# A change to a kernel

A Trainium2 kernel in raw Bass. Each change is traced through the code before it is run; then its result is given, and at the end why.

## The inputs

From the reference program:

~~~python
kernel_name = 'mk_gnn_preln_d1_gnn_r8_5683ff'
_drawn_inputs = setup_inputs
def setup_inputs(seed: int=0):
    np.random.seed(seed)
    _w = jnp.asarray
    def _rec_inputs():
        import jax
        import jax.numpy as jnp
        _gk = jax.random.key(seed)
        x = -8.776e-05 + 1 * jax.random.normal(jax.random.fold_in(_gk, 1), (1250, 512), jnp.float32)
        src = jax.random.randint(jax.random.fold_in(_gk, 2), (40000,), 0, 1250, jnp.int32)
        dst = jnp.minimum((1250 * jax.random.uniform(jax.random.fold_in(_gk, 3), (40000,)) ** 2.0).astype(jnp.int32), 9999)
        _o = jnp.argsort(dst, stable=True)
        src = src[_o]
        dst = dst[_o]
        return (x, src, dst)
    x, src, dst = _rec_inputs()
    def _L0_gnn_setup():
        import jax, jax.numpy as jnp
        import numpy as np
        N_NODES = 1250
        N_EDGES = 20000
        D_FEAT = 512
        OUT_CH = 512
        key = jax.random.key(seed)
        k1, k2, k3, k4 = jax.random.split(key, 4)
        x = jax.random.normal(k1, (N_NODES, D_FEAT), dtype=jnp.float32)
        edge_index = jax.random.randint(k2, (N_EDGES, 2), 0, N_NODES, dtype=jnp.int64)
        W = jax.random.normal(k3, (OUT_CH, 2 * D_FEAT), dtype=jnp.float32) / np.sqrt(2 * D_FEAT)
        b = jax.random.normal(k4, (OUT_CH,), dtype=jnp.float32) * 0.01
        return {'x': x, 'edge_index': edge_index, 'num_local_nodes': N_NODES, 'W': W, 'b': b}
    _L0_gnn_all = _L0_gnn_setup()
    _L0_gnn_in = {k: v for k, v in _L0_gnn_all.items() if k in ('W', 'b')}
    del _L0_gnn_all
    return {'x': x, 'src': src, 'dst': dst, 'L0_gnn_W': _L0_gnn_in['W'], 'L0_gnn_b': _L0_gnn_in['b']}
def setup_inputs(seed=0):
    import zlib
    import numpy as np
    out = dict(_drawn_inputs(seed))
    spreads = {}
    factors = {'L0_gnn_b': 4.142}
    for name, (base, spread) in spreads.items():
        noise = np.random.default_rng([zlib.crc32(name.encode()), seed]).standard_normal(out[name].shape)
        drawn = base * np.exp(spread * noise) if base else spread * noise
        out[name] = jnp.asarray(drawn.astype(out[name].dtype))
    for name, factor in factors.items():
        out[name] = (out[name] * factor).astype(out[name].dtype)
    return out
~~~

## The kernel

This version passes the check below.

~~~python
from contextlib import ExitStack
import concourse.bass as bass
from concourse import mybir
ALU = mybir.AluOpType
ACT = mybir.ActivationFunctionType
F32 = mybir.dt.float32
F16 = mybir.dt.float16
F32R = mybir.dt.float32r
I32 = mybir.dt.int32
P = 128
EPS = 1e-5
GROUP = 2
def bass_gnn_edge_messages(nc, x, src, dst, wt, bias, out):
    N, D = x.shape
    (E,) = src.shape
    KC = D // P
    NB = -(-N // P)
    LAST = N - (NB - 1) * P
    EP = max(p for p in range(1, P + 1) if E % p == 0)
    EC = E // EP
    GS = GROUP * P
    NG = (E + NB * (GS - 1)) // GS
    NT = NG * GROUP
    assert NT <= 512 and EC % NB == 0 and D == 512
    B = 8
    BATCHES = EC // B
    RB = 5
    EARLY = 2
    PAIRS = (NB - EARLY) // 2
    BPT = BATCHES // PAIRS
    FIRST = BPT // 4 * 2
    R = 8
    FROM_DRAM = (3, 7)
    SPREAD = [j for j in range(R) if j not in FROM_DRAM]
    RA = len(SPREAD)
    M4, U3 = 4, 3
    TURNS = NT // R
    assert (NB - EARLY) % 2 == 0 and BATCHES % PAIRS == 0 and BPT % RB == 0 and RA % (2 * U3) == 0
    v_rows = nc.dram_tensor("v_rows", [N, D], F32, kind="Internal").ap()
    u_rows = nc.dram_tensor("u_rows", [N, D], F32, kind="Internal").ap()
    with ExitStack() as ctx:
        def sb(name, shape, dt):
            return ctx.enter_context(nc.sbuf_tensor(name, shape, dt))
        def sem(name):
            return ctx.enter_context(nc.semaphore(name))
        bank = [ctx.enter_context(nc.psum_tensor(f"bank{i}", [P, 512], F32)) for i in range(8)]
        acc = sb("acc", [P, NB, D], F32)
        w_sb = sb("w_sb", [P, 2 * KC, D], F32)
        b_sb = sb("b_sb", [P, D], F32)
        iota1 = sb("iota1", [P, P], F32)
        iota16 = sb("iota16", [P, NT], F16)
        pcol = sb("pcol", [P, 1], F32)
        ident = sb("ident", [P, P], F32)
        earlier = sb("earlier", [P, P], F32)
        ones = sb("ones", [P, 512], F32)
        zeros = sb("zeros", [EP, P], F16)
        iota_b = sb("iota_b", [P, P, B], F16)
        group_no = sb("group_no", [P, NG], F32)
        eps_col = sb("eps_col", [P, 1], F32)
        src_i = sb("src_i", [EP, EC], I32)
        dst_i = sb("dst_i", [EP, EC], I32)
        tmp_i = sb("tmp_i", [EP, EC], I32)
        blk_i = sb("blk_i", [EP, EC], I32)
        blk_f = sb("blk_f", [EP, EC], F32)
        node1 = sb("node1", [EP, EC], F32)
        dst_h = sb("dst_h", [EP, EC], F16)
        cnt = sb("cnt", [EP, NB], F32)
        pos = sb("pos", [EP, EC], F32)
        pos_i = sb("pos_i", [EP, EC], I32)
        pos_hi_i = sb("pos_hi_i", [EP, EC], I32)
        pos_lo = sb("pos_lo", [EP, EC], F16)
        pos_hi = sb("pos_hi", [EP, EC], F32)
        tot_i = sb("tot_i", [P, NB], I32)
        ngr_i = sb("ngr_i", [P, NB], I32)
        ngr = sb("ngr", [P, NB], F32)
        g_end = sb("g_end", [P, NB], F32)
        g_start = sb("g_start", [P, NB], F32)
        off = sb("off", [P, NB], F32)
        gb_f = sb("gb_f", [P, NG], F32)
        gb_i = sb("gb_i", [1, NG], I32)
        stats = sb("stats", [P, NB, 6], F32)
        mv = sb("mv", [P, NB, 2], F32)
        std = sb("std", [P, NB], F32)
        rstd = sb("rstd", [P, NB], F32)
        nmr = sb("nmr", [P, NB], F32)
        h = sb("h", [P, 2, D], F32)
        hT = sb("hT", [P, 2, D], F32)
        v_out = sb("v_out", [P, 2, D], F32)
        u_f = sb("u_f", [P, 2, D], F32)
        u2 = sb("u2", [P, 2, NB, D], F32R)
        hot_lo = sb("hot_lo", [EP, RB, P, B], F16)
        hot_lo_d = sb("hot_lo_d", [EP, RB, P, B], F16)
        hot_lo_s = sb("hot_lo_s", [EP, RB, B, P], F16)
        slot_dst = sb("slot_dst", [P, NT + R], I32)
        slot_src = sb("slot_src", [P, NT + R], I32)
        slot_node1 = sb("slot_node1", [P, NT], F32)
        node0 = sb("node0", [P, NT], F32)
        window = sb("window", [P, R], I32)
        window_u = sb("window_u", [P, len(FROM_DRAM)], I32)
        hot = sb("hot", [P, R, P], F32)
        hotT = sb("hotT", [P, U3, P], F32R)
        rings = sb("rings", [P, R + RA + M4, D], F32)
        v_t, pre, msg = rings[:, 0:R, :], rings[:, R:R + RA, :], rings[:, R + RA:, :]
        flat = rings[0:EP].rearrange("p r d -> p (r d)")
        in_blk, running = (flat[:, n * NB * EC:(n + 1) * NB * EC].rearrange("p (b c) -> p b c", b=NB)
                           for n in range(2))
        hot_hi = flat.bitcast(F16)[:, 0:RB * B * NT].rearrange("p (m c t) -> p m c t", m=RB, c=B)
        place_d, place_s = bank[0], bank[1]
        ps_hT, ps_cnt = bank[2], bank[3]
        ps_u, ps_v = bank[4:6], bank[6:8]
        ps_spread = [bank[i] for i in (0, 1, 2)]
        ps_hotT = [bank[i] for i in (4, 5)]
        ps_agg = [bank[i] for i in (6, 7)]
        src_in, dst_in, b_in = sem("src_in"), sem("dst_in"), sem("b_in")
        w_in = [sem(f"w_in{i}") for i in range(2)]
        x_in = [sem(f"x_in{i}") for i in range(2)]
        rest_zero = sem("rest_zero")
        first_consts, consts = sem("first_consts"), sem("consts")
        masks = sem("masks")
        dve_step = sem("dve_step")
        counted, summed = sem("counted"), sem("summed")
        mv_ready, std_ready, norm_ready = sem("mv_ready"), sem("std_ready"), sem("norm_ready")
        h_ready, hT_done, hT_ready = sem("h_ready"), sem("hT_done"), sem("hT_ready")
        u_done, v_done = sem("u_done"), sem("v_done")
        u_biased, u_high, u_low = sem("u_biased"), sem("u_high"), sem("u_low")
        v_copied = sem("v_copied")
        v_stored = [sem(f"v_stored{i}") for i in range(2)]
        u_stored = [sem(f"u_stored{i}") for i in range(2)]
        room = sem("room")
        lo_ready, operands_d, operands_s = sem("lo_ready"), sem("operands_d"), sem("operands_s")
        tables, nodes_ready, src_table = sem("tables"), sem("nodes_ready"), sem("src_table")
        groups_ready = sem("groups_ready")
        window_ready = sem("window_ready")
        v_landed = [sem(f"v_landed{i}") for i in range(R)]
        uv_landed = [sem(f"uv_landed{i}") for i in range(len(FROM_DRAM))]
        hot_ready, hotT_done, hotT_ready = sem("hot_ready"), sem("hotT_done"), sem("hotT_ready")
        spread, pre_ready, msg_ready = sem("spread"), sem("pre_ready"), sem("msg_ready")
        slot_free = sem("slot_free")
        gathers_let = sem("gathers_let")
        summed_tiles, added = sem("summed_tiles"), sem("added")
        out_stored = sem("out_stored")
        def tile(i, j):
            return i * R + j
        def nth_spread(i, j):
            return (i + j // R) * RA + SPREAD.index(j % R)
        def is_spread(j):
            return j % R in SPREAD
        def exists(i, j):
            return not isinstance(i, int) or 0 <= tile(i, j) < NT
        def at_least(i, j, n):
            return not isinstance(i, int) or tile(i, j) >= n
        def turns(eng, step, steps):
            for j in range(R):
                step(0, j)
            with eng.Fori(1, TURNS) as i:
                for j in range(R):
                    step(i, j)
            for k in range(TURNS * R, steps):
                step(k // R, k % R)
        def is_block(g):
            return not isinstance(g, int) or g < NB
        def prepare_turns(eng, block_work, batch, ahead=False, between=None):
            def turn(o):
                for par in range(2):
                    own = range(FIRST) if par == 0 else range(FIRST, BPT)
                    if ahead:
                        block_work(o * 2 + EARLY + par, par, o)
                    for m in own:
                        batch(o * BPT + m, m % RB)
                        if m == own[1] and not ahead:
                            block_work(o * 2 + EARLY + par, par, o)
            with eng.Fori(0, PAIRS - 1) as o:
                turn(o)
            if between is not None:
                between()
            turn(PAIRS - 1)
        block = ctx.enter_context(nc.Block())
        @block.sync
        def _(sp):
            sp.dma_start(acc[:, 0:EARLY, :], x[0:EARLY * P, :].rearrange("(b p) d -> p b d", p=P)).then_inc(x_in[0], 16)
            sp.dma_start(src_i[:], src.rearrange("(p c) -> p c", p=EP)).then_inc(src_in, 16)
            for part in range(2):
                sp.dma_start(w_sb[:, part * KC:(part + 1) * KC, :],
                             wt[part * D:(part + 1) * D, :].rearrange("(c p) o -> p c o", p=P)).then_inc(w_in[part], 16)
            sp.dma_start(acc[:, EARLY:NB - 1, :],
                         x[EARLY * P:(NB - 1) * P, :].rearrange("(b p) d -> p b d", p=P)).then_inc(x_in[1], 16)
            sp.wait_ge(rest_zero, 1)
            sp.dma_start(acc[0:LAST, NB - 1, :], x[(NB - 1) * P:N, :]).then_inc(x_in[1], 16)
            sp.dma_start(dst_i[:], dst.rearrange("(p c) -> p c", p=EP)).then_inc(dst_in, 16)
            sp.dma_start(b_sb[:], bias.rearrange("(a d) -> a d", a=1).to_broadcast([P, D])).then_inc(b_in, 16)
            for g in range(NB):
                rows = P if g < NB - 1 else LAST
                sp.wait_ge(v_copied, g + 1)
                sp.dma_start(v_rows[g * P:g * P + rows, :], v_out[0:rows, g % 2, :]).then_inc(v_stored[g % 2], 16)
                sp.wait_ge(u_biased, g + 1)
                sp.dma_start(u_rows[g * P:g * P + rows, :], u_f[0:rows, g % 2, :]).then_inc(u_stored[g % 2], 16)
            sp.wait_ge(added, NG)
            sp.dma_start(out[0:(NB - 1) * P, :].rearrange("(b p) d -> p b d", p=P),
                         acc[:, 0:NB - 1, :]).then_inc(out_stored, 16)
            sp.dma_start(out[(NB - 1) * P:N, :], acc[0:LAST, NB - 1, :]).then_inc(out_stored, 16)
            sp.wait_ge(out_stored, 32)
        @block.gpsimd
        def _(pool):
            nc.gpsimd.iota(iota1[:], pattern=[[1, P]], base=1, channel_multiplier=0,
                           allow_small_or_imprecise_dtypes=True).then_inc(first_consts, 1)
            nc.gpsimd.iota(pcol[:], pattern=[[1, 1]], base=1, channel_multiplier=1,
                           allow_small_or_imprecise_dtypes=True).then_inc(first_consts, 1)
            nc.gpsimd.memset(acc[:, NB - 1, :], 0.0).then_inc(rest_zero, 1)
            nc.gpsimd.memset(zeros[:], 0.0).then_inc(consts, 1)
            nc.gpsimd.iota(iota16[:], pattern=[[1, NT]], base=0, channel_multiplier=0,
                           allow_small_or_imprecise_dtypes=True).then_inc(consts, 1)
            nc.gpsimd.iota(iota_b[:], pattern=[[1, P], [0, B]], base=0, channel_multiplier=0,
                           allow_small_or_imprecise_dtypes=True).then_inc(consts, 1)
            nc.gpsimd.iota(group_no[:], pattern=[[1, NG]], base=0, channel_multiplier=0,
                           allow_small_or_imprecise_dtypes=True).then_inc(consts, 1)
            for g in range(NB):
                pool.wait_ge(u_high, g + 1)
                nc.gpsimd.tensor_tensor(u2[:, 1, g, :], u_f[:, g % 2, :], u2[:, 0, g, :],
                                        ALU.subtract).then_inc(u_low, 1)
            for par in range(2):
                pool.wait_ge(v_stored[par], 16 * ((NB + 1 - par) // 2))
                pool.wait_ge(u_stored[par], 16 * ((NB + 1 - par) // 2))
            pool.wait_ge(window_ready, 1)
            def step(i, j):
                if exists(i, j):
                    if at_least(i, j, R):
                        pool.wait_ge(slot_free, tile(i, j) - R + 1)
                        pool.sem_inc(gathers_let, 1)
                    nc.gpsimd.indirect_dma_start(
                        out=v_t[:, j, :], out_offset=None, in_=v_rows,
                        in_offset=bass.IndirectOffsetOnAxis(ap=window[:, j:j + 1], axis=0),
                    ).then_inc(v_landed[j], 16)
                if not is_spread(j - 3) and exists(i, j - 3) and at_least(i, j - 3, 0):
                    jj = (j - 3) % R
                    n = FROM_DRAM.index(jj)
                    if not at_least(i, j - 3, R):
                        pool.wait_ge(window_ready, 2)
                    pool.wait_ge(v_landed[jj], 16 * (i + (j - 3) // R + 1))
                    pool.sem_inc(gathers_let, 1)
                    nc.gpsimd.indirect_dma_start(
                        out=v_t[:, jj, :], out_offset=None, in_=u_rows,
                        in_offset=bass.IndirectOffsetOnAxis(ap=window_u[:, n:n + 1], axis=0),
                        compute_op=ALU.add,
                    ).then_inc(uv_landed[n], 16)
            turns(pool, step, NT + 3)
        @block.vector
        def _(dve):
            chain = [0]
            def link(ins):
                chain[0] += 1
                ins.then_inc(dve_step, 1)
                dve.wait_ge(dve_step, chain[0])
            def statistics(first, last, part):
                dve.wait_ge(x_in[part], 16 if part == 0 else 32)
                for b in range(first, last):
                    rows = P if b < NB - 1 else LAST
                    ins = nc.vector.bn_stats(stats[0:rows, b, :], acc[0:rows, b, :])
                link(ins)
                for b in range(first, last):
                    rows = P if b < NB - 1 else LAST
                    ins = nc.vector.bn_aggr(mv[0:rows, b, :], stats[0:rows, b, :])
                ins.then_inc(mv_ready, 1)
            def norms(first, last, part):
                dve.wait_ge(std_ready, part + 1)
                link(nc.vector.reciprocal(rstd[:, first:last], std[:, first:last]))
                nc.vector.scalar_tensor_tensor(nmr[:, first:last], mv[:, first:last, 0], -1.0, rstd[:, first:last],
                                               ALU.mult, ALU.mult).then_inc(norm_ready, 1)
            nc.vector.memset(ones[:], 1.0)
            nc.vector.memset(eps_col[:], EPS)
            nc.vector.memset(mv[:, NB - 1, :], 0.0)
            nc.vector.memset(slot_dst[:, NT:NT + R], 0)
            nc.vector.memset(slot_src[:, NT:NT + R], 0)
            dve.wait_ge(first_consts, 2)
            nc.vector.tensor_scalar(ident[:], iota1[:], pcol[:], None, ALU.is_equal)
            nc.vector.tensor_scalar(earlier[:], iota1[:], pcol[:], None, ALU.is_gt).then_inc(masks, 1)
            statistics(0, EARLY, 0)
            dve.wait_ge(src_in, 16)
            nc.vector.tensor_scalar(blk_i[:], src_i[:], 7, None, ALU.arith_shift_right)
            link(nc.vector.tensor_scalar(tmp_i[:], src_i[:], P - 1, None, ALU.bitwise_and))
            norms(0, EARLY, 0)
            nc.vector.tensor_scalar(node1[:], tmp_i[:], 1.0, None, ALU.add)
            link(nc.vector.tensor_copy(blk_f[:], blk_i[:]))
            for b in range(NB):
                last = nc.vector.tensor_scalar(in_blk[:, b, :], blk_f[:], float(b), None, ALU.is_equal)
            link(last)
            for b in range(NB):
                last = nc.vector.tensor_tensor_scan(running[:, b, :], ones[0:EP, 0:EC], in_blk[:, b, :],
                                                    0.0, ALU.mult, ALU.add)
            link(last)
            nc.vector.tensor_copy(cnt[:], running[:, :, EC - 1]).then_inc(counted, 1)
            statistics(EARLY, NB, 1)
            dve.wait_ge(summed, 1)
            link(nc.vector.tensor_scalar(tot_i[:], ps_cnt[:, 16:16 + NB], float(GS - 1), None, ALU.add))
            link(nc.vector.tensor_scalar(ngr_i[:], tot_i[:], GS.bit_length() - 1, None, ALU.arith_shift_right))
            link(nc.vector.tensor_copy(ngr[:], ngr_i[:]))
            link(nc.vector.tensor_tensor_scan(g_end[:], ones[:, 0:NB], ngr[:], 0.0, ALU.mult, ALU.add))
            link(nc.vector.tensor_tensor(g_start[:], g_end[:], ngr[:], ALU.subtract))
            link(nc.vector.tensor_scalar(off[:], g_start[:], float(GS), -1.0, ALU.mult, ALU.add))
            link(nc.vector.tensor_tensor(off[0:EP, :], off[0:EP, :], ps_cnt[0:EP, 0:NB], ALU.add))
            for b in range(NB):
                last = nc.vector.scalar_tensor_tensor(running[:, b, :], running[:, b, :], off[0:EP, b:b + 1],
                                                      in_blk[:, b, :], ALU.add, ALU.mult)
            link(last)
            norms(EARLY, NB, 1)
            link(nc.vector.tensor_reduce(pos[:], running[:].rearrange("p b c -> p c b"),
                                         mybir.AxisListType.X, ALU.add))
            link(nc.vector.tensor_copy(pos_i[:], pos[:]))
            nc.vector.tensor_scalar(pos_hi_i[:], pos_i[:], 7, None, ALU.arith_shift_right)
            link(nc.vector.tensor_scalar(tmp_i[:], pos_i[:], P - 1, None, ALU.bitwise_and))
            nc.vector.tensor_copy(pos_lo[:], tmp_i[:])
            nc.vector.tensor_copy(pos_hi[:], pos_hi_i[:])
            dve.wait_ge(dst_in, 16)
            link(nc.vector.tensor_copy(dst_h[:], dst_i[:]))
            dve.wait_ge(b_in, 16)
            def bias_u(g, par, o):
                dve.wait_ge(u_done, g + 1)
                if o is not None:
                    dve.wait_ge(u_low, g - 1)
                    dve.wait_ge(u_stored[par], 16 * (o + 1))
                nc.vector.tensor_tensor(u_f[:, par, :], ps_u[par][:], b_sb[:], ALU.add).then_inc(u_biased, 1)
            bias_u(0, 0, None)
            bias_u(1, 1, None)
            dve.wait_ge(consts, 4)
            def group_blocks():
                link(nc.vector.tensor_scalar(gb_f[:], group_no[:], g_end[:, 0:1], None, ALU.is_ge))
                for b in range(1, NB - 1):
                    link(nc.vector.scalar_tensor_tensor(gb_f[:], group_no[:], g_end[:, b:b + 1], gb_f[:],
                                                        ALU.is_ge, ALU.add))
                nc.vector.tensor_copy(gb_i[:], gb_f[0:1, :]).then_inc(groups_ready, 1)
            def batch(m, par):
                dve.wait_ge(room, m + 1)
                cols = bass.ds(m * B, B)
                def over_slots(t):
                    return t[:, cols].rearrange("p (a c) -> p a c", a=1).to_broadcast([EP, P, B])
                nc.vector.tensor_tensor(hot_lo[:, par], iota_b[0:EP], over_slots(pos_lo),
                                        ALU.is_equal).then_inc(lo_ready, 1)
                for c in range(B):
                    nc.vector.tensor_scalar(hot_hi[:, par, c, :], iota16[0:EP, :], pos_hi[:, bass.ds(m * B + c, 1)],
                                            None, ALU.is_equal)
                dve.wait_ge(lo_ready, m + 1)
                nc.vector.tensor_tensor(hot_lo_d[:, par], hot_lo[:, par], over_slots(dst_h),
                                        ALU.mult).then_inc(operands_d, 1)
            prepare_turns(dve, bias_u, batch, between=group_blocks)
            dve.wait_ge(room, BATCHES + RB)
            nc.vector.tensor_copy(slot_dst[:, 0:NT], place_d[:, 0:NT]).then_inc(tables, 1)
            nc.vector.tensor_copy(slot_node1[:], place_s[:, 0:NT]).then_inc(nodes_ready, 1)
            dve.wait_ge(nodes_ready, 1)
            link(nc.vector.tensor_scalar(node0[:], slot_node1[:], -1.0, 0.0, ALU.add, ALU.max))
            nc.vector.scalar_tensor_tensor(
                slot_src[:, 0:NT].rearrange("p (g t) -> p g t", t=GROUP),
                gb_f[:].rearrange("p (g a) -> p g a", a=1).to_broadcast([P, NG, GROUP]), float(P),
                node0[:].rearrange("p (g t) -> p g t", t=GROUP), ALU.mult, ALU.add).then_inc(src_table, 1)
            def one_hot(i, j):
                if at_least(i, j, R):
                    dve.wait_ge(summed_tiles, tile(i, j) - R + 1)
                nc.vector.tensor_scalar(hot[:, j % R, :], iota1[:], slot_node1[:, bass.ds(tile(i, j), 1)], None,
                                        ALU.is_equal).then_inc(hot_ready, 1)
            for j in range(3):
                one_hot(0, j)
            def step(i, j):
                if is_spread(j) and exists(i, j):
                    n = SPREAD.index(j)
                    dve.wait_ge(v_landed[j], 16 * (i + 1))
                    dve.wait_ge(spread, nth_spread(i, j) + 1)
                    nc.vector.tensor_tensor(pre[:, n, :], v_t[:, j, :], ps_spread[n % U3][:],
                                            ALU.add).then_inc(pre_ready, 1)
                if exists(i, j + 3):
                    one_hot(i, j + 3)
                if j % GROUP == 0 and at_least(i, j, 2 * GROUP):
                    s = i * (R // GROUP) + (j // GROUP - 2)
                    dve.wait_ge(summed_tiles, s * GROUP + GROUP)
                    if at_least(i, j, 2 * GROUP + 1):
                        dve.wait_ge(added, s)
                    b = dve.value_load(gb_i[0:1, bass.ds(s, 1)], min_val=0, max_val=NB - 1)
                    a = acc[:, bass.ds(b, 1), :].rearrange("p a d -> p (a d)")
                    nc.vector.tensor_tensor(a, a, ps_agg[(j // GROUP) % 2][:], ALU.add).then_inc(added, 1)
            turns(dve, step, NT + 3)
        @block.scalar
        def _(act):
            def normalize(g, par):
                nc.scalar.activation(h[:, par, :], acc[:, bass.ds(g, 1), :].rearrange("p a d -> p (a d)"),
                                     ACT.Relu, bias=nmr[:, bass.ds(g, 1)],
                                     scale=rstd[:, bass.ds(g, 1)]).then_inc(h_ready, 1)
            def turned_h(g, par):
                act.wait_ge(hT_done, g + 1)
                nc.scalar.copy(hT[:, par, :], ps_hT[:]).then_inc(hT_ready, 1)
            def parts(g, par, o):
                act.wait_ge(v_done, g + 1)
                if o is not None:
                    act.wait_ge(v_stored[par], 16 * (o + 1))
                nc.scalar.copy(v_out[:, par, :], ps_v[par][:]).then_inc(v_copied, 1)
                act.wait_ge(u_biased, g + 1)
                nc.scalar.copy(u2[:, 0, bass.ds(g, 1), :].rearrange("p a d -> p (a d)"),
                               u_f[:, par, :]).then_inc(u_high, 1)
            act.wait_ge(mv_ready, 1)
            nc.scalar.activation(std[:, 0:EARLY], mv[:, 0:EARLY, 1], ACT.Sqrt, bias=eps_col[:]).then_inc(std_ready, 1)
            act.wait_ge(norm_ready, 1)
            for g in range(EARLY):
                normalize(g, g)
            turned_h(0, 0)
            turned_h(1, 1)
            act.wait_ge(mv_ready, 2)
            nc.scalar.activation(std[:, EARLY:NB], mv[:, EARLY:NB, 1], ACT.Sqrt,
                                 bias=eps_col[:]).then_inc(std_ready, 1)
            act.wait_ge(norm_ready, 2)
            normalize(2, 0)
            normalize(3, 1)
            act.wait_ge(v_done, 1)
            turned_h(2, 0)
            parts(0, 0, None)
            parts(1, 1, None)
            def block_work(g, par, o):
                parts(g, par, o)
                if is_block(g + 1):
                    turned_h(g + 1, 1 - par)
                if is_block(g + 2):
                    normalize(g + 2, par)
            def batch(m, par):
                act.wait_ge(lo_ready, m + 1)
                for c in range(B):
                    ins = nc.scalar.activation(hot_lo_s[:, par, c, :], hot_lo[:, par, :, c], ACT.Copy,
                                               scale=node1[:, bass.ds(m * B + c, 1)])
                ins.then_inc(operands_s, 1)
            prepare_turns(act, block_work, batch)
            act.wait_ge(tables, 1)
            nc.scalar.copy(window[:], slot_dst[:, 0:R]).then_inc(window_ready, 1)
            act.wait_ge(src_table, 1)
            for n, j in enumerate(FROM_DRAM):
                ins = nc.scalar.copy(window_u[:, n:n + 1], slot_src[:, j:j + 1])
            ins.then_inc(window_ready, 1)
            def turned(i, j):
                n = SPREAD.index(j % R)
                act.wait_ge(hotT_done, nth_spread(i, j) + 1)
                nc.scalar.copy(hotT[:, n % U3, :], ps_hotT[n % 2][:, 0:P]).then_inc(hotT_ready, 1)
            turned(0, 0)
            def step(i, j):
                if is_spread(j + 1) and exists(i, j + 1):
                    turned(i, j + 1)
                if is_spread(j):
                    act.wait_ge(pre_ready, nth_spread(i, j) + 1)
                    taken = pre[:, SPREAD.index(j), :]
                else:
                    act.wait_ge(uv_landed[FROM_DRAM.index(j)], 16 * (i + 1))
                    taken = v_t[:, j, :]
                if at_least(i, j, M4):
                    act.wait_ge(summed_tiles, tile(i, j) - M4 + 1)
                nc.scalar.activation(msg[:, j % M4, :], taken, ACT.Relu).then_inc(msg_ready, 1)
                if not is_spread(j):
                    n = FROM_DRAM.index(j)
                    nc.scalar.copy(window_u[:, n:n + 1], slot_src[:, bass.ds(tile(i, j) + R, 1)])
                nc.scalar.copy(window[:, j:j + 1], slot_dst[:, bass.ds(tile(i, j) + R, 1)]).then_inc(slot_free, 1)
            turns(act, step, NT)
        @block.tensor
        def _(pe):
            def turn_h(g, par):
                pe.wait_ge(h_ready, g + 1)
                for c in range(KC):
                    last = nc.tensor.transpose(ps_hT[:, c * P:(c + 1) * P], h[:, par, c * P:(c + 1) * P], ident[:])
                last.then_inc(hT_done, 1)
            def product(g, par, o):
                pe.wait_ge(hT_ready, g + 1)
                if o is not None:
                    pe.wait_ge(u_biased, g - 1)
                else:
                    pe.wait_ge(w_in[0], 16)
                for c in range(KC):
                    last = nc.tensor.matmul(ps_u[par][:], hT[:, par, c * P:(c + 1) * P], w_sb[:, c, :],
                                            start=(c == 0), stop=(c == KC - 1))
                last.then_inc(u_done, 1)
                if o is not None:
                    pe.wait_ge(v_copied, g - 1)
                else:
                    pe.wait_ge(w_in[1], 16)
                for c in range(KC):
                    last = nc.tensor.matmul(ps_v[par][:], hT[:, par, c * P:(c + 1) * P], w_sb[:, KC + c, :],
                                            start=(c == 0), stop=(c == KC - 1))
                last.then_inc(v_done, 1)
            pe.sem_inc(room, RB)
            pe.wait_ge(masks, 1)
            turn_h(0, 0)
            pe.wait_ge(hT_ready, 1)
            turn_h(1, 1)
            product(0, 0, None)
            pe.wait_ge(counted, 1)
            nc.tensor.matmul(ps_cnt[0:EP, 0:NB], earlier[0:EP, 0:EP], cnt[:], start=True, stop=True)
            nc.tensor.matmul(ps_cnt[:, 16:16 + NB], ones[0:EP, 0:P], cnt[:], start=True, stop=True).then_inc(summed, 1)
            product(1, 1, None)
            turn_h(2, 0)
            pe.wait_ge(consts, 2)
            for table in (place_d, place_s):
                nc.tensor.matmul(table[:, 0:NT], zeros[:], iota16[0:EP, :], start=True, stop=False,
                                 skip_group_check=True)
            def block_work(g, par, o):
                product(g, par, o)
                if is_block(g + 1):
                    turn_h(g + 1, 1 - par)
            def batch(m, par):
                pe.wait_ge(operands_d, m + 1)
                pe.wait_ge(operands_s, m + 1)
                for c in range(B):
                    end = isinstance(m, int) and m == BATCHES - 1 and c == B - 1
                    nc.tensor.matmul(place_d[:, 0:NT], hot_lo_d[:, par, :, c], hot_hi[:, par, c, :],
                                     start=False, stop=end, skip_group_check=True)
                    last = nc.tensor.matmul(place_s[:, 0:NT], hot_lo_s[:, par, c, :], hot_hi[:, par, c, :],
                                            start=False, stop=end, skip_group_check=True)
                last.then_inc(room, 1)
            prepare_turns(pe, block_work, batch, ahead=True)
            pe.wait_ge(nodes_ready, 1)
            pe.wait_ge(groups_ready, 1)
            pe.wait_ge(u_low, NB)
            group_block = [None]
            def turn_hot(i, j):
                n = SPREAD.index(j % R)
                pe.wait_ge(hot_ready, tile(i, j) + 1)
                nc.tensor.transpose(ps_hotT[n % 2][:, 0:P], hot[:, j % R, :], ident[:]).then_inc(hotT_done, 1)
            turn_hot(0, 0)
            turn_hot(0, 1)
            def step(i, j):
                if exists(i, j):
                    if j % GROUP == 0:
                        group_block[0] = pe.value_load(gb_i[0:1, bass.ds(i * (R // GROUP) + j // GROUP, 1)],
                                                       min_val=0, max_val=NB - 1)
                    if is_spread(j):
                        n = SPREAD.index(j)
                        pe.wait_ge(hotT_ready, nth_spread(i, j) + 1)
                        for part in range(2):
                            last = nc.tensor.matmul(
                                ps_spread[n % U3][:], hotT[:, n % U3, :],
                                u2[:, part, bass.ds(group_block[0], 1), :].rearrange("p a d -> p (a d)"),
                                start=(part == 0), stop=(part == 1))
                        last.then_inc(spread, 1)
                if is_spread(j + 2) and exists(i, j + 2):
                    turn_hot(i, j + 2)
                if at_least(i, j, 2):
                    t = (j - 2) % R
                    if t % GROUP == 0 and not exists(i, j + 2):
                        pe.wait_ge(added, (tile(i, j) - 2) // GROUP - 1)
                    pe.wait_ge(msg_ready, tile(i, j) - 1)
                    nc.tensor.matmul(ps_agg[(t // GROUP) % 2][:], hot[:, t, :], msg[:, t % M4, :],
                                     start=(t % GROUP == 0), stop=(t % GROUP == GROUP - 1)).then_inc(summed_tiles, 1)
            turns(pe, step, NT + 2)
def kernel(**inputs):
    import numpy as np
    import concourse.bacc as bacc
    from concourse.bass_utils import run_bass_kernel_spmd
    nc = bacc.Bacc("TRN2", target_bir_lowering=False, num_devices=1)
    laid = {
        "x": np.ascontiguousarray(inputs["x"]),
        "src": np.ascontiguousarray(inputs["src"]),
        "dst": np.ascontiguousarray(inputs["dst"]),
        "wt": np.ascontiguousarray(np.asarray(inputs["L0_gnn_W"]).T),
        "bias": np.ascontiguousarray(inputs["L0_gnn_b"]),
    }
    args = {k: nc.dram_tensor(f"in_{k}", a.shape, mybir.dt.from_np(a.dtype), kind="ExternalInput").ap()
            for k, a in laid.items()}
    out = nc.dram_tensor("out_0", laid["x"].shape, F32, kind="ExternalOutput").ap()
    bass_gnn_edge_messages(nc, args["x"], args["src"], args["dst"], args["wt"], args["bias"], out)
    r = run_bass_kernel_spmd(nc, [{f"in_{k}": a for k, a in laid.items()}], core_ids=[0])
    return r.results[0]["out_0"]
~~~

## The check

Each version is built for the chip and then run in the instruction-level simulator with its race detector on. The run must end, and the outputs must be finite and agree with the reference within bounds. A version can fail by a data race, a semaphore race, a deadlock, NaN or inf, wrong values, a read of memory that it has not written, or a refusal by the build. The simulator fills memory that was never written with NaN and refuses most reads of bytes that still belong to an earlier tile. The race detector takes semaphore waits and drains, with what follows from them, as order. Queue order serves between TensorE's matmuls and transposes, except in the row-tile case below; on another engine it does not order a compute instruction's write after an earlier compute instruction's read, whatever the distance. It also counts as data races, when nothing orders them, two engines on one PSUM bank and 32-partition quadrant, reads included; two matmuls from different row tiles of one tiling mode into one bank and quadrant; and two Pool instructions in which different Q7 cores both read or both write the same 16 partitions, the cores being counted from each operand's start partition. A wait on an engine's compute instruction covers its earlier compute instructions. Most reads of SBUF or PSUM bytes last written under another tensor's name are refused, padding included.

## Change 1, to the kernel above

~~~diff
--- before.py
+++ after.py
@@ -30,12 +30,15 @@
     BPT = BATCHES // PAIRS
     FIRST = BPT // 4 * 2
     R = 8
-    FROM_DRAM = (3, 7)
+    FROM_DRAM = (4,)
     SPREAD = [j for j in range(R) if j not in FROM_DRAM]
+    SPLIT = (1, 5)
+    WHOLE = [j for j in range(R) if j not in SPLIT]
     RA = len(SPREAD)
-    M4, U3 = 4, 3
+    LAG = 3
+    U4 = 4
     TURNS = NT // R
-    assert (NB - EARLY) % 2 == 0 and BATCHES % PAIRS == 0 and BPT % RB == 0 and RA % (2 * U3) == 0
+    assert (NB - EARLY) % 2 == 0 and BATCHES % PAIRS == 0 and BPT % RB == 0
     v_rows = nc.dram_tensor("v_rows", [N, D], F32, kind="Internal").ap()
     u_rows = nc.dram_tensor("u_rows", [N, D], F32, kind="Internal").ap()
     with ExitStack() as ctx:
@@ -52,7 +55,7 @@
         pcol = sb("pcol", [P, 1], F32)
         ident = sb("ident", [P, P], F32)
         earlier = sb("earlier", [P, P], F32)
-        ones = sb("ones", [P, 512], F32)
+        ones = sb("ones", [P, EC], F32)
         zeros = sb("zeros", [EP, P], F16)
         iota_b = sb("iota_b", [P, P, B], F16)
         group_no = sb("group_no", [P, NG], F32)
@@ -67,7 +70,6 @@
         cnt = sb("cnt", [EP, NB], F32)
         pos = sb("pos", [EP, EC], F32)
         pos_i = sb("pos_i", [EP, EC], I32)
-        pos_hi_i = sb("pos_hi_i", [EP, EC], I32)
         pos_lo = sb("pos_lo", [EP, EC], F16)
         pos_hi = sb("pos_hi", [EP, EC], F32)
         tot_i = sb("tot_i", [P, NB], I32)
@@ -97,10 +99,13 @@
         node0 = sb("node0", [P, NT], F32)
         window = sb("window", [P, R], I32)
         window_u = sb("window_u", [P, len(FROM_DRAM)], I32)
-        hot = sb("hot", [P, R, P], F32)
-        hotT = sb("hotT", [P, U3, P], F32R)
-        rings = sb("rings", [P, R + RA + M4, D], F32)
+        ident_r = sb("ident_r", [P, P], F32R)
+        hot = sb("hot", [P, R, P], F32R)
+        hotT = sb("hotT", [P, U4, P], F32R)
+        rings = sb("rings", [P, R + RA + len(WHOLE), D], F32)
         v_t, pre, msg = rings[:, 0:R, :], rings[:, R:R + RA, :], rings[:, R + RA:, :]
+        msg_high = sb("msg_high", [P, len(SPLIT), D], F32R)
+        msg_low = sb("msg_low", [P, len(SPLIT), D], F32R)
         flat = rings[0:EP].rearrange("p r d -> p (r d)")
         in_blk, running = (flat[:, n * NB * EC:(n + 1) * NB * EC].rearrange("p (b c) -> p b c", b=NB)
                            for n in range(2))
@@ -108,7 +113,7 @@
         place_d, place_s = bank[0], bank[1]
         ps_hT, ps_cnt = bank[2], bank[3]
         ps_u, ps_v = bank[4:6], bank[6:8]
-        ps_spread = [bank[i] for i in (0, 1, 2)]
+        ps_spread = bank[0:4]
         ps_hotT = [bank[i] for i in (4, 5)]
         ps_agg = [bank[i] for i in (6, 7)]
         src_in, dst_in, b_in = sem("src_in"), sem("dst_in"), sem("b_in")
@@ -135,6 +140,7 @@
         uv_landed = [sem(f"uv_landed{i}") for i in range(len(FROM_DRAM))]
         hot_ready, hotT_done, hotT_ready = sem("hot_ready"), sem("hotT_done"), sem("hotT_ready")
         spread, pre_ready, msg_ready = sem("spread"), sem("pre_ready"), sem("msg_ready")
+        split_ready = sem("split_ready")
         slot_free = sem("slot_free")
         gathers_let = sem("gathers_let")
         summed_tiles, added = sem("summed_tiles"), sem("added")
@@ -143,6 +149,10 @@
             return i * R + j
         def nth_spread(i, j):
             return (i + j // R) * RA + SPREAD.index(j % R)
+        def nth_split(i, j):
+            return (i + j // R) * len(SPLIT) + SPLIT.index(j % R)
+        def is_split(j):
+            return j % R in SPLIT
         def is_spread(j):
             return j % R in SPREAD
         def exists(i, j):
@@ -273,6 +283,7 @@
             dve.wait_ge(first_consts, 2)
             nc.vector.tensor_scalar(ident[:], iota1[:], pcol[:], None, ALU.is_equal)
             nc.vector.tensor_scalar(earlier[:], iota1[:], pcol[:], None, ALU.is_gt).then_inc(masks, 1)
+            nc.vector.tensor_scalar(ident_r[:], iota1[:], pcol[:], None, ALU.is_equal)
             statistics(0, EARLY, 0)
             dve.wait_ge(src_in, 16)
             nc.vector.tensor_scalar(blk_i[:], src_i[:], 7, None, ALU.arith_shift_right)
@@ -305,10 +316,10 @@
             link(nc.vector.tensor_reduce(pos[:], running[:].rearrange("p b c -> p c b"),
                                          mybir.AxisListType.X, ALU.add))
             link(nc.vector.tensor_copy(pos_i[:], pos[:]))
-            nc.vector.tensor_scalar(pos_hi_i[:], pos_i[:], 7, None, ALU.arith_shift_right)
+            nc.vector.tensor_scalar(blk_i[:], pos_i[:], 7, None, ALU.arith_shift_right)
             link(nc.vector.tensor_scalar(tmp_i[:], pos_i[:], P - 1, None, ALU.bitwise_and))
             nc.vector.tensor_copy(pos_lo[:], tmp_i[:])
-            nc.vector.tensor_copy(pos_hi[:], pos_hi_i[:])
+            nc.vector.tensor_copy(pos_hi[:], blk_i[:])
             dve.wait_ge(dst_in, 16)
             link(nc.vector.tensor_copy(dst_h[:], dst_i[:]))
             dve.wait_ge(b_in, 16)
@@ -362,19 +373,25 @@
                     n = SPREAD.index(j)
                     dve.wait_ge(v_landed[j], 16 * (i + 1))
                     dve.wait_ge(spread, nth_spread(i, j) + 1)
-                    nc.vector.tensor_tensor(pre[:, n, :], v_t[:, j, :], ps_spread[n % U3][:],
+                    nc.vector.tensor_tensor(pre[:, n, :], v_t[:, j, :], ps_spread[j % U4][:],
                                             ALU.add).then_inc(pre_ready, 1)
+                if is_split(j - 1) and exists(i, j - 1) and at_least(i, j - 1, 0):
+                    jj = (j - 1) % R
+                    n = SPLIT.index(jj)
+                    dve.wait_ge(msg_ready, tile(i, j))
+                    nc.vector.scalar_tensor_tensor(msg_low[:, n, :], pre[:, SPREAD.index(jj), :], 0.0,
+                                                   msg_high[:, n, :], ALU.max, ALU.subtract).then_inc(split_ready, 1)
                 if exists(i, j + 3):
                     one_hot(i, j + 3)
-                if j % GROUP == 0 and at_least(i, j, 2 * GROUP):
-                    s = i * (R // GROUP) + (j // GROUP - 2)
+                if j % GROUP == 1 and at_least(i, j, LAG + GROUP):
+                    s = i * (R // GROUP) + ((j - LAG - GROUP) // GROUP)
                     dve.wait_ge(summed_tiles, s * GROUP + GROUP)
-                    if at_least(i, j, 2 * GROUP + 1):
+                    if at_least(i, j, LAG + GROUP + 1):
                         dve.wait_ge(added, s)
                     b = dve.value_load(gb_i[0:1, bass.ds(s, 1)], min_val=0, max_val=NB - 1)
                     a = acc[:, bass.ds(b, 1), :].rearrange("p a d -> p (a d)")
-                    nc.vector.tensor_tensor(a, a, ps_agg[(j // GROUP) % 2][:], ALU.add).then_inc(added, 1)
-            turns(dve, step, NT + 3)
+                    nc.vector.tensor_tensor(a, a, ps_agg[((j - LAG - GROUP) // GROUP) % 2][:], ALU.add).then_inc(added, 1)
+            turns(dve, step, NT + LAG + GROUP - 1)
         @block.scalar
         def _(act):
             def normalize(g, par):
@@ -429,9 +446,8 @@
                 ins = nc.scalar.copy(window_u[:, n:n + 1], slot_src[:, j:j + 1])
             ins.then_inc(window_ready, 1)
             def turned(i, j):
-                n = SPREAD.index(j % R)
                 act.wait_ge(hotT_done, nth_spread(i, j) + 1)
-                nc.scalar.copy(hotT[:, n % U3, :], ps_hotT[n % 2][:, 0:P]).then_inc(hotT_ready, 1)
+                nc.scalar.copy(hotT[:, j % U4, :], ps_hotT[j % 2][:, 0:P]).then_inc(hotT_ready, 1)
             turned(0, 0)
             def step(i, j):
                 if is_spread(j + 1) and exists(i, j + 1):
@@ -442,9 +458,8 @@
                 else:
                     act.wait_ge(uv_landed[FROM_DRAM.index(j)], 16 * (i + 1))
                     taken = v_t[:, j, :]
-                if at_least(i, j, M4):
-                    act.wait_ge(summed_tiles, tile(i, j) - M4 + 1)
-                nc.scalar.activation(msg[:, j % M4, :], taken, ACT.Relu).then_inc(msg_ready, 1)
+                kept = msg_high[:, SPLIT.index(j), :] if is_split(j) else msg[:, WHOLE.index(j), :]
+                nc.scalar.activation(kept, taken, ACT.Relu).then_inc(msg_ready, 1)
                 if not is_spread(j):
                     n = FROM_DRAM.index(j)
                     nc.scalar.copy(window_u[:, n:n + 1], slot_src[:, bass.ds(tile(i, j) + R, 1)])
@@ -510,9 +525,9 @@
             pe.wait_ge(u_low, NB)
             group_block = [None]
             def turn_hot(i, j):
-                n = SPREAD.index(j % R)
                 pe.wait_ge(hot_ready, tile(i, j) + 1)
-                nc.tensor.transpose(ps_hotT[n % 2][:, 0:P], hot[:, j % R, :], ident[:]).then_inc(hotT_done, 1)
+                nc.tensor.matmul(ps_hotT[j % 2][:, 0:P], hot[:, j % R, :], ident_r[:],
+                                 start=True, stop=True).then_inc(hotT_done, 1)
             turn_hot(0, 0)
             turn_hot(0, 1)
             def step(i, j):
@@ -521,24 +536,32 @@
                         group_block[0] = pe.value_load(gb_i[0:1, bass.ds(i * (R // GROUP) + j // GROUP, 1)],
                                                        min_val=0, max_val=NB - 1)
                     if is_spread(j):
-                        n = SPREAD.index(j)
                         pe.wait_ge(hotT_ready, nth_spread(i, j) + 1)
                         for part in range(2):
                             last = nc.tensor.matmul(
-                                ps_spread[n % U3][:], hotT[:, n % U3, :],
+                                ps_spread[j % U4][:], hotT[:, j % U4, :],
                                 u2[:, part, bass.ds(group_block[0], 1), :].rearrange("p a d -> p (a d)"),
                                 start=(part == 0), stop=(part == 1))
                         last.then_inc(spread, 1)
                 if is_spread(j + 2) and exists(i, j + 2):
                     turn_hot(i, j + 2)
-                if at_least(i, j, 2):
-                    t = (j - 2) % R
+                if at_least(i, j, LAG):
+                    t = (j - LAG) % R
                     if t % GROUP == 0 and not exists(i, j + 2):
-                        pe.wait_ge(added, (tile(i, j) - 2) // GROUP - 1)
-                    pe.wait_ge(msg_ready, tile(i, j) - 1)
-                    nc.tensor.matmul(ps_agg[(t // GROUP) % 2][:], hot[:, t, :], msg[:, t % M4, :],
-                                     start=(t % GROUP == 0), stop=(t % GROUP == GROUP - 1)).then_inc(summed_tiles, 1)
-            turns(pe, step, NT + 2)
+                        pe.wait_ge(added, (tile(i, j) - LAG) // GROUP - 1)
+                    if is_split(t):
+                        pe.wait_ge(split_ready, nth_split(i, j - LAG) + 1)
+                        parts = [(hot[:, t, :], msg_high[:, SPLIT.index(t), :]),
+                                 (hot[:, t, :], msg_low[:, SPLIT.index(t), :])]
+                    else:
+                        pe.wait_ge(msg_ready, tile(i, j) - LAG + 1)
+                        parts = [(hot[:, t, :].bitcast(F32), msg[:, WHOLE.index(t), :])]
+                    for n, (lhsT, rhs) in enumerate(parts):
+                        last = nc.tensor.matmul(ps_agg[(t // GROUP) % 2][:], lhsT, rhs,
+                                                start=(t % GROUP == 0 and n == 0),
+                                                stop=(t % GROUP == GROUP - 1 and n == len(parts) - 1))
+                    last.then_inc(summed_tiles, 1)
+            turns(pe, step, NT + LAG)
 def kernel(**inputs):
     import numpy as np
     import concourse.bacc as bacc
~~~

### Trace

1. Hunks in order.
- Constants: FROM_DRAM becomes (4,), so SPREAD = [0,1,2,3,5,6,7] and RA = 7. SPLIT = (1,5), WHOLE = [0,2,3,4,6,7], LAG = 3, U4 = 4. The RA assertion goes.
- `ones` shrinks from 512 to EC columns; `pos_hi_i` goes and `blk_i` serves for it.
- `ident_r` is new; `hot` becomes F32R; `hotT` gets 4 slots; `rings` has 8+7+6 = 21 rows; `msg_high` and `msg_low` are new.
- `ps_spread` is banks 0 to 3, indexed j%4; `ps_hotT` is indexed j%2.
- `split_ready`, `nth_split` and `is_split` are new.
- DVE: `ident_r` write, split subtraction, accumulation moved to odd j with LAG.
- ACT: `kept` replaces the M4 ring, and the `summed_tiles` wait is removed.
- PE: transpose becomes a matmul, the sum lags by 3 steps, split tiles take two matmuls.

2. Shapes: NB = 10, EP = 125, EC = 320, NG = 42550//256 = 166, NT = 332, TURNS = 41, so static tails begin at k = 328.

3. Does SBUF fit? Bytes per partition:
- acc 20480, w_sb 16384, b_sb 2048, iota1 512, iota16 664, pcol 4, ident and earlier 1024, ones 1280, zeros 256, iota_b 2048, group_no 664, eps 4: 45368.
- Six 1280-byte edge tables 7680, dst_h 640, cnt 40, pos family 4480, six 40-byte tables 240, gb 1328, stats 240, mv/std/rstd/nmr 200: 60216.
- h, hT, v_out, u_f 16384; u2 40960; three hot_lo 30720: 148280.
- Slot tables 5376, windows 36, ident_r 512, hot 4096, hotT 2048, rings 43008, msg_high and msg_low 8192: 211548.
The Trainium skill gives 224 KiB less 16 KiB of descriptor scratch, about 208 KiB. That leaves about 1,300 bytes; rounding every tensor up to 32 bytes adds about 450. It fits, narrowly.

4. `ones[0:EP, 0:EC]`, `ones[:, 0:NB]` and `ones[0:EP, 0:P]` stay within 320 columns. The old `blk_i` read into `blk_f` is followed by `link`. The new shift into `blk_i` precedes the linked `tmp_i`, whose wait covers it before `pos_hi` is copied.

5. Ring aliasing: `hot_hi` ends at 26560 bytes, inside `pre` (16384 to 30720). DVE overwrites `pre` only after `room, BATCHES + RB`; Pool's gathers follow `window_ready`, behind `tables`. `msg` has no alias.

6. New operands. `lhsT.T @ rhs` with `hot` and `ident_r` gives the transposed one-hot, matching the old result. `ident_r` is compared from 1-based `iota1` and `pcol`, and a later `hot_ready` covers its write before PE reads it. Both fp32r matmul operands are F32R tensors, written as such; the whole path uses `.bitcast(F32)` with F32 `msg`. The subtraction computes max(pre,0) − msg_high, the rounding remainder, so the sum keeps precision. All operands start at partition 0.

7. `ps_hotT`: j = 3 and j = 5 are successive transposes into bank 5. Can PE write 5 while ACT reads 3? `turn_hot` of 5 is in PE step 3, after `pe.wait_ge(hotT_ready, nth_spread(i, j) + 1)` for tile 3. Tile 6 goes to bank 4 in step 4, whose last user, tile 2, was waited for in step 2. The other trips wait for j before writing j+2.

8. `ps_spread`: PE step j writes bank j%4. `hotT_ready` for j comes from ACT step j−1, after ACT waited `pre_ready` for j−2, or j−3 where j−2 is tile 4. DVE has therefore read tile j−4. First uses: banks 0 and 1 were read before `nodes_ready`, bank 2 before the last `hT_ready`, bank 3 (`ps_cnt`) earlier in DVE order than `nodes_ready`. For `hotT[j%4]`, ACT's `hotT_done` for j comes after PE's spread matmul of j−2.

9. Removed ACT wait: what now keeps `msg` and `msg_high` from being overwritten? `one_hot` of t+8 runs in DVE step t+5 and waits `summed_tiles` ≥ t+1. `pre` of t+8 is written in step t+8, and ACT waits for that `pre_ready`. For tile 4, ACT's preceding wait on tile j = 3, DVE step t+7, already follows step t+5. The same path orders `msg_low` writes after PE.

10. DVE's own read of `pre` by the subtraction, then its write eight tiles later: queue order alone does not count. The chain is `split_ready`, PE's wait, `summed_tiles`, the `one_hot` wait. The earlier read-after-write is closed by `dve.wait_ge(msg_ready, tile(i, j))`, which at step t+1 means ACT finished t, itself after `pre_ready`.

11. `split_ready` counts: tile 1 is summed at j = 4 with wait 2i+1; tile 5 at j = 0 of the next turn, `nth_split(i, -3)` = (i−1)·2+1, wait 2i. At i = 1 that is 2, correct. In the tail, tile 329 is split at j = 2 with `msg_ready` ≥ 330, and tile 333 is excluded by `exists`.

12. Accumulation: group s is added in DVE step 2s+5. PE begins group s in step 2s+3, where bank s%2 needs added group s−2, DVE step 2s+1. Before that sum PE calls `turn_hot` of 2s+5, always odd and thus spread, whose one-hot is in DVE step 2s+2. At the tail j = 3 (s = 164) waits `added` ≥ 163, and j = 5 waits 164. DVE runs to k = 335, giving s = 162 to 165; `added` reaches 166 as SP expects. At i = 1, j = 1, s = 2 and bank 0 agree.

13. Cycles? DVE step k at an add needs PE step k−1, which needs `one_hot` of k+1 (DVE step k−2), `hotT_ready` of k−1, and a split from DVE step k−3 at latest. `pre` in step k needs PE's step-k spread; PE step k−1 before it needs only DVE steps up to k−2. The subtraction needs ACT step k−1, whose `turned` of k comes from PE step k−2. All dependencies go backward.

14. Pool: only j = 7 issues the add for tile 4. `window_ready` totals 2. ACT refills `window_u` after `uv_landed`, and `slot_free` precedes the next use. Tile 332 in the tail does not exist, and step 334 ends at j = 6.

15. No fault was found. The riskiest access is ACT's unguarded write of `kept`; `dve.wait_ge(summed_tiles, tile(i, j) - R + 1)` ahead of `pre_ready` closes it. What remains uncertain is about 1 KiB of SBUF slack and unseen builder checks on F32R. The version is expected to pass.

Verdict before the run: it passes the check (chance of passing: 88 in 100).

### Result

The version passed the check.

## Why change 1 passed

A near version failed with a data race:

~~~text
PsumBankConflict: PSUM bank conflict (core 0): PE WRITE(bank7) and the earlier DVE READ(bank7) both use PSUM bank 7, partitions 0-31, and nothing orders them: the earlier instruction is DVE instruction #527 and engine PE is only synchronized with DVE instructions through #526.
Prior Instruction I-1315 : DVE TensorTensor out=[dt.float32@acc_set:R[DVE_tmp_1320][[5120, 128], [1, 512]]] in=[dt.float32@acc_set:R[DVE_tmp_1320][[5120, 128], [1, 512]], dt.float32@bank7_set:[[512, 128], [1, 512]]] op=AluOpType.add  update:S[added]++1
[cut]
~~~

From that version to this one:

~~~diff
--- before.py
+++ after.py
@@ -31,5 +31,5 @@
     FIRST = BPT // 4 * 2
     R = 8
-    FROM_DRAM = (3,)
+    FROM_DRAM = (4,)
     SPREAD = [j for j in range(R) if j not in FROM_DRAM]
     SPLIT = (1, 5)
~~~

The version holds because every group's first aggregation matmul is preceded on PE by a wait that covers DVE's read of the same bank. Group s starts in PE step 2s+3 and reuses the bank read for group s−2 in DVE step 2s+1. In that PE step `turn_hot(i, j + 2)` waits `hot_ready` for tile 2s+5, whose one-hot DVE issues in step 2s+2, after the add. Tile 2s+5 is always odd, and `FROM_DRAM = (4,)` keeps every odd tile spread, so the call is never skipped. The tail uses the explicit `added` wait.

With `FROM_DRAM = (3,)`, the only differing line, the call is skipped when 2s+5 ≡ 3 mod 8, so s is odd and the bank is 7. For s = 3, PE step 9 has only waited for the one-hot of tile 10, which DVE issues in step 7 just before the add of group 1. The message matches: PE is synchronized "through #526" and the bank 7 read is #527. That #526 is this one-hot is likely.

The earlier kernel started groups in step 2s+2, where the tile turned is even; `FROM_DRAM = (3, 7)` left even tiles spread.

The rule, two engines on one bank and quadrant, is in the message and the Trainium skill's PSUM page, which also describes it as an error on the chip.

The trace in hindsight. The forecast was right. Step 12 decided it: "always odd and thus spread" is exactly what the near version breaks, and it checked the tail separately. Recounting gives 211548 bytes in step 3 and `added` waits of 163 and 164 in step 12. Step 15 named the write of `kept` as riskiest, although the near version shows the bank reuse of step 12 to be the tighter place. The doubts left open there, the narrow SBUF slack and the builder's F32R checks, rested on unseen rules; the pass settles both for the build.

To carry over. When a kernel orders a PSUM bank's reuse through a wait inside a conditional call, list which tiles skip the call after a change to the tile set or lag, and check that none of the skipped calls was the wait ahead of a matmul that reuses the bank.
